# A change to a kernel

A Trainium2 kernel in raw Bass. Each change is traced through the code before it is run; then its result is given, and at the end why.

## The inputs

From the reference program:

~~~python
kernel_name = 'mk_xattn_seq_d1_seqx_r8_5d478d'
_drawn_inputs = setup_inputs
def setup_inputs(seed: int=0):
    np.random.seed(seed)
    _w = jnp.asarray
    def _rec_inputs():
        import jax
        import jax.numpy as jnp
        _rk = jax.random.key(seed)
        x = -0.0002928 + 1 * jax.random.normal(jax.random.fold_in(_rk, 1), (1, 1024, 128), jnp.float32)
        _lenS = 1024 - jax.random.randint(jax.random.fold_in(_rk, 7), (1,), 0, max(1, 1024 // 4) + 1, jnp.int32)
        _lenS2 = 6404 - jax.random.randint(jax.random.fold_in(_rk, 8), (1,), 0, max(1, 6404 // 4) + 1, jnp.int32)
        _ctx_1024P = jax.random.normal(jax.random.fold_in(_rk, 11), (1, 16, 128), jnp.float32)
        _ctx_1024c = jax.random.dirichlet(jax.random.fold_in(_rk, 511), 0.3 * jnp.ones((16,), jnp.float32), (1, 6404))
        _ctx_1024t = jnp.einsum('bsk,bkd->bsd', _ctx_1024c, _ctx_1024P)
        _ctx_1024t = _ctx_1024t * jax.lax.rsqrt(jnp.mean(jnp.square(_ctx_1024t)) + 1e-12) * 0.953939
        ctx_1024 = -1.39393e-06 + 0.999914 * (_ctx_1024t + 0.3 * jax.random.normal(jax.random.fold_in(_rk, 611), (1, 6404, 128), jnp.float32))
        return (x, ctx_1024)
    x, ctx_1024 = _rec_inputs()
    def _L0_xattn_setup():
        import jax, jax.numpy as jnp
        import numpy as np
        N_HEADS, D_MODEL, D_K, D_V = (16, 128, 64, 64)
        B, S = (2, 256)
        key = jax.random.key(seed)
        k = jax.random.split(key, 7)
        s = 1.0 / np.sqrt(D_MODEL)
        return {'input_Q': jax.random.normal(k[0], (B, S, D_MODEL), jnp.float32), 'input_K': jax.random.normal(k[1], (B, S, D_MODEL), jnp.float32), 'input_V': jax.random.normal(k[2], (B, S, D_MODEL), jnp.float32), 'W_Q': jax.random.normal(k[3], (D_MODEL, N_HEADS * D_K), jnp.float32) * s, 'W_K': jax.random.normal(k[4], (D_MODEL, N_HEADS * D_K), jnp.float32) * s, 'W_V': jax.random.normal(k[5], (D_MODEL, N_HEADS * D_V), jnp.float32) * s, 'W_O': jax.random.normal(k[6], (N_HEADS * D_V, D_MODEL), jnp.float32) * s}
    _L0_xattn_all = _L0_xattn_setup()
    _L0_xattn_in = {k: v for k, v in _L0_xattn_all.items() if k in ('W_Q', 'W_K', 'W_V', 'W_O')}
    del _L0_xattn_all
    return {'x': x, 'ctx_1024': ctx_1024, 'L0_xattn_W_Q': _L0_xattn_in['W_Q'], 'L0_xattn_W_K': _L0_xattn_in['W_K'], 'L0_xattn_W_V': _L0_xattn_in['W_V'], 'L0_xattn_W_O': _L0_xattn_in['W_O']}
def setup_inputs(seed=0):
    import zlib
    import numpy as np
    out = dict(_drawn_inputs(seed))
    spreads = {}
    factors = {}
    for name, (base, spread) in spreads.items():
        noise = np.random.default_rng([zlib.crc32(name.encode()), seed]).standard_normal(out[name].shape)
        drawn = base * np.exp(spread * noise) if base else spread * noise
        out[name] = jnp.asarray(drawn.astype(out[name].dtype))
    for name, factor in factors.items():
        out[name] = (out[name] * factor).astype(out[name].dtype)
    return out
~~~

## The kernel

This version passes the check below.

~~~python
import concourse.bass as bass
from concourse import mybir
from contextlib import ExitStack
F32 = mybir.dt.float32
I32 = mybir.dt.int32
ALU = mybir.AluOpType
ACT = mybir.ActivationFunctionType
AX = mybir.AxisListType
def cross_attention_kernel(nc: bass.Bass, xT: bass.AP, x: bass.AP, ctxT: bass.AP, w_q: bass.AP,
                           w_k: bass.AP, w_v: bass.AP, w_o: bass.AP, out: bass.AP):
    D, NQ = xT.shape
    NK = ctxT.shape[1]
    HD = w_q.shape[1]
    DH = 64
    PAIRS = HD // (2 * DH)
    SCALE = float(DH) ** -0.5
    P = 128
    QH = 512
    NQH = NQ // QH
    QT = NQ // P
    PASSES = PAIRS * NQH
    CHUNKS = -(-NK // P)
    LAST_KEYS = NK - (CHUNKS - 1) * P
    UNITS = PASSES * CHUNKS
    BLOCK = 4
    BK = BLOCK * P
    FULL_BLOCKS = NK // BK
    TAIL_KEYS = NK - FULL_BLOCKS * BK
    TAIL_CHUNKS = CHUNKS - FULL_BLOCKS * BLOCK
    TAIL_COLS = TAIL_CHUNKS * P
    BLOCKS = FULL_BLOCKS + 1
    KEY_COLS = CHUNKS * P
    TAIL_AT = FULL_BLOCKS * BK
    AHEAD = 2
    RING = 4
    EPS = 1e-5
    WARM_UP = 2
    SUM_MOST, SUM_LEAST = 1e20, 1e-20
    INV_PIECES = 2
    INV_STEPS = (3, 5)
    LIMIT_STEPS = (7, 9)
    assert NQH == 2 and BLOCKS == 13 and TAIL_CHUNKS == 3 and QT == 8
    def work_at(t, c):
        pair, h = t // 2, t % 2
        if c == 0 and t > 0:
            return ("d", t - 1, 0)
        if h == 0:
            if t == 0 and c in (0, 1, 7):
                return {0: ("k", 0, 1), 1: ("v", 0, 1), 7: ("q", 0, 1)}[c]
            if c % 4 == 2 and (c + 6) // 4 < BLOCKS:
                return ("k", pair, (c + 6) // 4)
            if c % 4 == 0 and c >= 4 and (c + 4) // 4 < BLOCKS:
                return ("v", pair, (c + 4) // 4)
        elif pair + 1 < PAIRS and c in (34, 36, 38, 40, 42, 44):
            n = (c - 34) // 2
            return (("q", "q", "k", "v", "k", "v")[n], pair + 1, (0, 1, 0, 0, 1, 1)[n])
        return None
    FIRST = [("k", 0, 0), ("q", 0, 0), ("v", 0, 0)]
    COUNT = {}
    for found in FIRST + [work_at(t, c) for t in range(PASSES) for c in range(CHUNKS)] + [("d", PASSES - 1, 0)]:
        if found is not None:
            COUNT[found] = len(COUNT) + 1
    ctx = ExitStack()
    with ctx:
        def sb(name, shape, dt=F32):
            return ctx.enter_context(nc.sbuf_tensor(name, shape, dt))
        def pb(name, shape):
            return ctx.enter_context(nc.psum_tensor(name, shape, F32))
        def sem(name):
            return ctx.enter_context(nc.semaphore(name))
        xT_sb = sb("xT_sb", [P, NQ])
        x_sb = sb("x_sb", [P, QT, D])
        wo_sb = sb("wo_sb", [P, PAIRS, D])
        wq_sb = sb("wq_sb", [P, HD])
        wk_sb = sb("wk_sb", [P, HD])
        wv_sb = sb("wv_sb", [P, HD])
        ctx_all = sb("ctx_all", [P, KEY_COLS])
        k_all = sb("k_all", [P, KEY_COLS])
        v_all = sb("v_all", [P, CHUNKS, 2 * DH])
        q_sb = sb("q_sb", [P, 2, NQ])
        probs = sb("probs", [P, RING, 2 * QH])
        sums = sb("sums", [P, 2, 2 * QH])
        o_a = sb("o_a", [P, QH])
        o_b = sb("o_b", [P, QH])
        inv_sum = sb("inv_sum", [P, QH])
        limits = sb("limits", [P, 2, PASSES])
        attn = sb("attn", [P, PAIRS, NQ])
        y = sb("y", [P, QT, D])
        stats = sb("stats", [P, QT, 6])
        mean_var = sb("mean_var", [P, QT, 2])
        inv_var = sb("inv_var", [P, QT])
        rstd = sb("rstd", [P, QT])
        ones = sb("ones", [P, DH])
        extremes = sb("extremes", [P, 2])
        in_range = sb("in_range", [P, 2])
        exact = sb("exact", [P, 1])
        use_general = sb("use_general", [1, 1], I32)
        g_row = k_all[:, 0:KEY_COLS]
        g_w = sb("g_w", [P, 3, 2 * DH])
        g_q = sb("g_q", [P, P])
        g_k = sb("g_k", [P, BK])
        g_v = sb("g_v", [P, 2 * DH])
        g_p = sb("g_p", [P, P])
        g_pT = sb("g_pT", [P, P])
        g_acc = sb("g_acc", [P, P])
        g_max = sb("g_max", [P, 1])
        g_bias = sb("g_bias", [P, 1])
        g_sum = sb("g_sum", [P, 1])
        g_inv = sb("g_inv", [P, 1])
        identity = sb("identity", [P, P])
        s_ps = pb("s_ps", [P, 2, 2 * QH])
        o_ps = pb("o_ps", [P, 2, QH])
        w_ps = pb("w_ps", [P, 2, QH])
        kq_ps, v_ps = w_ps[:, 0, :], w_ps[:, 1, :]
        y_ps = [s_ps[:, 0, 0:D], s_ps[:, 0, QH:QH + D], s_ps[:, 1, 0:D], s_ps[:, 1, QH:QH + D],
                o_ps[:, 0, 0:D], o_ps[:, 1, 0:D], w_ps[:, 0, 0:D], w_ps[:, 1, 0:D]]
        x_loaded = [sem(f"x_loaded{i}") for i in range(NQH)]
        xres_loaded = sem("xres_loaded")
        ctx_loaded = [sem(f"ctx_loaded{i}") for i in range(BLOCKS)]
        first_w_loaded = {kind: sem(f"first_w{kind}_loaded") for kind in "kqv"}
        rest_w_loaded = sem("rest_w_loaded")
        zeros_ready = sem("zeros_ready")
        consts_ready = sem("consts_ready")
        work_done = sem("work_done")
        work_half = sem("work_half")
        work_ready = sem("work_ready")
        scores_ready = sem("scores_ready")
        probs_ready = sem("probs_ready")
        sums_done = sem("sums_done")
        pv_done = sem("pv_done")
        o_a_ready = sem("o_a_ready")
        o_b_ready = sem("o_b_ready")
        o_added = sem("o_added")
        inv_ready = sem("inv_ready")
        limits_done = sem("limits_done")
        norm_done = sem("norm_done")
        last_norm_done = sem("last_norm_done")
        y_done = sem("y_done")
        y_taken = sem("y_taken")
        ln_step = sem("ln_step")
        table_loaded = sem("table_loaded")
        inv_var_ready = sem("inv_var_ready")
        rstd_ready = sem("rstd_ready")
        ln_done = sem("ln_done")
        stored = sem("stored")
        identity_ready = sem("identity_ready")
        range_step = sem("range_step")
        exact_ready = sem("exact_ready")
        exact_counted = sem("exact_counted")
        choice_ready = sem("choice_ready")
        g_w_loaded = sem("g_w_loaded")
        g_ctx_loaded = sem("g_ctx_loaded")
        g_q_done = sem("g_q_done")
        g_q_ready = sem("g_q_ready")
        g_k_done = sem("g_k_done")
        g_k_ready = sem("g_k_ready")
        g_s_done = sem("g_s_done")
        g_taken = sem("g_taken")
        g_row_step = sem("g_row_step")
        g_exp_done = sem("g_exp_done")
        g_p_ready = sem("g_p_ready")
        g_vp_done = sem("g_vp_done")
        g_vp_ready = sem("g_vp_ready")
        g_pv_done = sem("g_pv_done")
        g_attn_done = sem("g_attn_done")
        def part(n):
            return slice(n * DH, (n + 1) * DH)
        def cols_in(b):
            return TAIL_COLS if b == FULL_BLOCKS else BK
        def banks_of(found):
            if found == FIRST[1]:
                return [o_ps[:, 0, :], o_ps[:, 1, :]]
            if found == FIRST[2]:
                return [s_ps[:, 1, 0:QH], s_ps[:, 1, QH:2 * QH]]
            return [w_ps[:, 0, :], w_ps[:, 1, :]]
        def target_of(found):
            kind, at, b = found
            if kind == "k":
                return k_all[:, b * BK:b * BK + cols_in(b)], cols_in(b)
            if kind == "v":
                n = cols_in(b) // P
                return v_all[:, b * BLOCK:b * BLOCK + n, :].rearrange("p n d -> p (n d)"), cols_in(b)
            if kind == "q":
                return q_sb[:, at % 2, b * QH:(b + 1) * QH], QH
            return inv_sum[:, :], QH
        G_CHUNKS_TAIL = TAIL_CHUNKS
        TAIL_SLOT = FULL_BLOCKS
        G_BLOCKS = BLOCKS
        G_TAKES = G_BLOCKS + CHUNKS
        def g_loops(eng, per_pair, per_tile, per_head):
            with eng.Fori(0, PAIRS) as pair:
                per_pair(pair)
                with eng.Fori(0, QT) as t:
                    per_tile(pair, t)
                    for head in range(2):
                        per_head(pair, t, head, 2 * QT * pair + 2 * t + head)
        def g_blocks(eng, body):
            with eng.Fori(0, FULL_BLOCKS) as b:
                body(b, 0)
            body(FULL_BLOCKS, TAIL_SLOT)
        def g_nothing(*_):
            pass
        def if_general(eng, program):
            eng.wait_ge(choice_ready, 1)
            chosen = eng.value_load(use_general[0:1, 0:1], min_val=0, max_val=1)
            with eng.If(chosen > 0):
                program()
        block = ctx.enter_context(nc.Block())
        @block.sync
        def _(sp):
            def load_ctx(b):
                n = TAIL_KEYS if b == FULL_BLOCKS else BK
                sp.dma_start(ctx_all[:, b * BK:b * BK + n], ctxT[:, b * BK:b * BK + n]).then_inc(ctx_loaded[b], 16)
            sp.dma_start(wk_sb[:, 0:2 * DH], w_k[:, 0:2 * DH]).then_inc(first_w_loaded["k"], 16)
            load_ctx(0)
            sp.dma_start(wv_sb[:, 0:2 * DH], w_v[:, 0:2 * DH]).then_inc(first_w_loaded["v"], 16)
            for b in range(1, BLOCKS):
                load_ctx(b)
            for w_sb, w in ((wq_sb, w_q), (wk_sb, w_k), (wv_sb, w_v)):
                sp.dma_start(w_sb[:, 2 * DH:HD], w[:, 2 * DH:HD]).then_inc(rest_w_loaded, 16)
            sp.dma_start(x_sb[:, :, :], x.rearrange("(t p) d -> p t d", p=P)).then_inc(xres_loaded, 16)
            sp.dma_start(wo_sb[:, :, :], w_o.rearrange("(t p) d -> p t d", p=P)).then_inc(xres_loaded, 16)
            def general():
                def load_weights(pair):
                    sp.wait_ge(g_taken, G_TAKES * 2 * QT * pair + 1)
                    for n, w in enumerate((w_q, w_k, w_v)):
                        sp.dma_start(g_w[:, n, :], w[:, bass.ds(pair * 2 * DH, 2 * DH)]).then_inc(g_w_loaded, 16)
                def load_blocks(pair, t, head, n):
                    for taken, step in ((0, 1), (G_BLOCKS, BLOCK)):
                        with sp.Fori(0, FULL_BLOCKS) as b:
                            sp.wait_ge(g_taken, G_TAKES * n + b * step + taken + 1)
                            sp.dma_start(ctx_all[:, 0:BK], ctxT[:, bass.ds(b * BK, BK)]).then_inc(g_ctx_loaded, 16)
                g_loops(sp, load_weights, g_nothing, load_blocks)
            def store(turn):
                for n in range(QT // 2):
                    sp.wait_ge(ln_done, QT * turn + 2 * n + 2)
                    sp.dma_start(out_t[:, 2 * n:2 * n + 2, :], y[:, 2 * n:2 * n + 2, :]).then_inc(stored, 16)
            def general_and_store():
                general()
                store(1)
                sp.wait_ge(stored, 2 * 16 * (QT // 2))
            out_t = out.rearrange("(t p) d -> p t d", p=P)
            store(0)
            sp.wait_ge(stored, 16 * (QT // 2))
            if_general(sp, general_and_store)
        @block.gpsimd
        def _(pool):
            nc.gpsimd.memset(ctx_all[:, NK:KEY_COLS], 0.0).then_inc(consts_ready, 1)
            nc.gpsimd.memset(ones[:, :], 1.0).then_inc(consts_ready, 1)
            nc.gpsimd.memset(identity[:, :], 0.0).then_inc(identity_ready, 1)
            pool.wait_ge(identity_ready, 1)
            nc.gpsimd.affine_select(out=identity[:, :], in_=identity[:, :], compare_op=ALU.not_equal, fill=1.0,
                                    base=0, pattern=[[-1, P]], channel_multiplier=1).then_inc(identity_ready, 1)
            for t in range(PASSES - 1):
                pair, h = t // 2, t % 2
                pool.wait_ge(o_a_ready, t + 1)
                pool.wait_ge(o_b_ready, t + 1)
                nc.gpsimd.tensor_tensor(out=o_b[:, :], in0=o_a[:, :], in1=o_b[:, :], op=ALU.add).then_inc(o_added, 1)
                pool.wait_ge(o_added, t + 1)
                pool.wait_ge(inv_ready, INV_PIECES * (t + 1))
                nc.gpsimd.tensor_tensor(out=attn[:, pair, h * QH:(h + 1) * QH], in0=o_b[:, :], in1=inv_sum[:, :],
                                        op=ALU.mult).then_inc(norm_done, 1)
        @block.tensor
        def _(pe):
            def scores(u):
                t, c = u // CHUNKS, u % CHUNKS
                pair, h = t // 2, t % 2
                if u >= 2:
                    pe.wait_ge(probs_ready, u - 1)
                if u == 0:
                    pe.wait_ge(work_ready, COUNT["q", 0, 0])
                if u == 1:
                    pe.wait_ge(work_ready, COUNT["v", 0, 0])
                if c == 0 and u > 0:
                    pe.wait_ge(work_ready, COUNT["q", pair, h])
                if c % BLOCK == 0 and h == 0:
                    pe.wait_ge(work_ready, COUNT["k", pair, c // BLOCK])
                for half in range(2):
                    for head in range(2):
                        last = nc.tensor.matmul(s_ps[part(half), u % 2, head * QH:(head + 1) * QH],
                                                k_all[part(head), c * P + half * DH:c * P + (half + 1) * DH],
                                                q_sb[part(head), pair % 2, h * QH:(h + 1) * QH], start=True, stop=True)
                last.then_inc(scores_ready, 1)
            def product(u):
                t, c = u // CHUNKS, u % CHUNKS
                if c == 0 and t > 0:
                    pe.wait_ge(o_a_ready, t)
                    pe.wait_ge(o_b_ready, t)
                if c % BLOCK == 0 and t % 2 == 0:
                    pe.wait_ge(work_ready, COUNT["v", t // 2, c // BLOCK])
                pe.wait_ge(probs_ready, u + 1)
                for rows in range(2):
                    for head in range(2):
                        last = nc.tensor.matmul(o_ps[part(head), rows, :], v_all[part(rows), c, part(head)],
                                                probs[part(rows), u % RING, head * QH:(head + 1) * QH],
                                                start=(c == 0), stop=(c == CHUNKS - 1))
                last.then_inc(pv_done, 1)
            def work(found):
                kind, at, b = found
                banks = banks_of(found)
                if found not in FIRST:
                    pe.wait_ge(work_ready, COUNT[found] - 1)
                if kind in "kqv":
                    if at == 0:
                        pe.wait_ge(first_w_loaded[kind], 16)
                    else:
                        pe.wait_ge(rest_w_loaded, 48)
                if kind in "kv" and at == 0:
                    pe.wait_ge(ctx_loaded[b], 16)
                    if b == FULL_BLOCKS:
                        pe.wait_ge(consts_ready, 2)
                if kind == "q" and at == 0:
                    pe.wait_ge(x_loaded[b], 16)
                if kind == "d":
                    pe.wait_ge(sums_done, CHUNKS * (at + 1))
                if kind == "v":
                    for m in range(cols_in(b) // P):
                        for rows in range(2):
                            for half in range(2):
                                at_key = b * BK + m * P + half * DH
                                last = nc.tensor.matmul(banks[rows][part(half), m * P:(m + 1) * P],
                                                        ctx_all[part(rows), at_key:at_key + DH],
                                                        wv_sb[part(rows), at * P:(at + 1) * P], start=True, stop=True)
                    last.then_inc(work_done, 1)
                    return
                for rows in range(2):
                    for head in range(2):
                        if kind == "k":
                            weights = wk_sb[part(rows), at * P + head * DH:at * P + (head + 1) * DH]
                            moving = ctx_all[part(rows), b * BK:b * BK + cols_in(b)]
                        elif kind == "q":
                            weights = wq_sb[part(rows), at * P + head * DH:at * P + (head + 1) * DH]
                            moving = xT_sb[part(rows), b * QH:(b + 1) * QH]
                        else:
                            weights = ones[part(rows), :]
                            moving = sums[part(rows), at % 2, head * QH:(head + 1) * QH]
                        n = target_of(found)[1]
                        last = nc.tensor.matmul(banks[rows][part(head), 0:n], weights, moving, start=True, stop=True)
                last.then_inc(work_done, 1)
            pe.wait_ge(consts_ready, 2)
            pe.wait_ge(zeros_ready, 1)
            for _ in range(WARM_UP):
                nc.tensor.matmul(s_ps[0:DH, 0, 0:QH], ones[:, :], o_a[:, :], start=True, stop=True)
            for found in FIRST:
                work(found)
            for u in range(AHEAD):
                scores(u)
            for u in range(UNITS):
                if u + AHEAD < UNITS:
                    scores(u + AHEAD)
                found = work_at(u // CHUNKS, u % CHUNKS)
                if found is not None:
                    work(found)
                product(u)
            work(("d", PASSES - 1, 0))
            def project_output(t, pairs):
                for pair in pairs:
                    last = nc.tensor.matmul(y_ps[t], attn[:, pair, t * P:(t + 1) * P], wo_sb[:, pair, :],
                                            start=(pair == 0), stop=(pair == PAIRS - 1))
                return last
            pe.wait_ge(xres_loaded, 32)
            pe.wait_ge(norm_done, PASSES - 1)
            pe.wait_ge(probs_ready, UNITS)
            for t in range(QT // 2):
                project_output(t, range(PAIRS)).then_inc(y_done, 1)
            pe.wait_ge(o_added, PASSES)
            for t in (4, 5):
                project_output(t, range(PAIRS - 1))
            pe.wait_ge(work_ready, COUNT["d", PASSES - 1, 0])
            for t in (6, 7):
                project_output(t, range(PAIRS - 1))
            pe.wait_ge(last_norm_done, 1)
            for t in range(QT // 2, QT):
                project_output(t, [PAIRS - 1]).then_inc(y_done, 1)
            pe.wait_ge(y_taken, QT)
            pe.wait_ge(exact_ready, 1)
            nc.tensor.matmul(s_ps[0:1, 0, 0:1], exact[:, :], ones[:, 0:1], start=True, stop=True).then_inc(exact_counted, 1)
            def general():
                pe.wait_ge(identity_ready, 2)
                def queries(pair, t):
                    pe.wait_ge(g_w_loaded, 48 * pair + 48)
                    pe.wait_ge(g_taken, G_TAKES * 2 * QT * pair + G_TAKES * 2 * t + 1)
                    nc.tensor.matmul(kq_ps[:, 0:P], g_w[:, 0, :], xT_sb[:, bass.ds(t * P, P)],
                                     start=True, stop=True).then_inc(g_q_done, 1)
                def head_of_tile(pair, t, head, n):
                    rows = slice(head * DH, (head + 1) * DH)
                    def block_scores(b, slot):
                        if slot != TAIL_SLOT:
                            pe.wait_ge(g_ctx_loaded, n * (32 * FULL_BLOCKS) + b * 16 + 16)
                        pe.wait_ge(g_q_ready, QT * pair + t + 1)
                        pe.wait_ge(g_taken, G_TAKES * n + b + 1)
                        cols, at = (TAIL_COLS, TAIL_AT) if slot == TAIL_SLOT else (BK, 0)
                        nc.tensor.matmul(kq_ps[:, 0:cols], g_w[:, 1, :], ctx_all[:, at:at + cols],
                                         start=True, stop=True).then_inc(g_k_done, 1)
                        pe.wait_ge(g_k_ready, G_BLOCKS * n + b + 1)
                        nc.tensor.matmul(s_ps[:, 0, 0:cols], g_q[rows, :], g_k[rows, 0:cols],
                                         start=True, stop=True).then_inc(g_s_done, 1)
                    g_blocks(pe, block_scores)
                    def block_product(b, slot):
                        if slot != TAIL_SLOT:
                            pe.wait_ge(g_ctx_loaded, n * (32 * FULL_BLOCKS) + b * 16 + (16 * FULL_BLOCKS + 16))
                        for m in range(G_CHUNKS_TAIL if slot == TAIL_SLOT else BLOCK):
                            k = CHUNKS * n + BLOCK * b + m
                            pe.wait_ge(g_p_ready, k + 1)
                            cols = (TAIL_AT if slot == TAIL_SLOT else 0) + m * P
                            nc.tensor.matmul(v_ps[:, 0:2 * DH], ctx_all[:, cols:cols + P], g_w[:, 2, :],
                                             start=True, stop=True)
                            nc.tensor.transpose(kq_ps[:, 0:P], g_p[:, :], identity[:, :]).then_inc(g_vp_done, 1)
                            pe.wait_ge(g_vp_ready, k + 1)
                            nc.tensor.matmul(o_ps[rows, 0, 0:P], g_v[:, rows], g_pT[:, :],
                                             start=True, stop=True).then_inc(g_pv_done, 1)
                    g_blocks(pe, block_product)
                g_loops(pe, g_nothing, queries, head_of_tile)
                pe.wait_ge(g_attn_done, 2 * QT * PAIRS)
                for t in range(QT):
                    project_output(t, range(PAIRS)).then_inc(y_done, 1)
            if_general(pe, general)
        @block.scalar
        def _(act):
            def exps(u):
                if u >= RING:
                    act.wait_ge(pv_done, u - RING + 1)
                    act.wait_ge(sums_done, u - RING + 1)
                act.wait_ge(scores_ready, u + 1)
                nc.scalar.activation(probs[:, u % RING, :], s_ps[:, u % 2, :], ACT.Exp, scale=SCALE).then_inc(probs_ready, 1)
            def take_half(found):
                target, n = target_of(found)
                if found[0] == "d" and found[1] > 0:
                    act.wait_ge(norm_done, found[1])
                    act.wait_ge(limits_done, 2 * found[1])
                act.wait_ge(work_done, COUNT[found])
                nc.scalar.activation(target, banks_of(found)[0][:, 0:n], ACT.Copy).then_inc(work_half, 1)
            act.dma_start(wq_sb[:, 0:2 * DH], w_q[:, 0:2 * DH]).then_inc(first_w_loaded["q"], 16)
            for h in range(NQH):
                act.dma_start(xT_sb[:, h * QH:(h + 1) * QH], xT[:, h * QH:(h + 1) * QH]).then_inc(x_loaded[h], 16)
            for found in FIRST:
                take_half(found)
            for u in range(AHEAD):
                exps(u)
            for u in range(UNITS):
                t, c = u // CHUNKS, u % CHUNKS
                if u + AHEAD < UNITS:
                    exps(u + AHEAD)
                found = work_at(t, c)
                if found is not None:
                    take_half(found)
                if c == CHUNKS - 1:
                    act.wait_ge(pv_done, u + 1)
                    if t > 0:
                        act.wait_ge(norm_done, t)
                    nc.scalar.activation(o_a[:, :], o_ps[:, 0, :], ACT.Copy).then_inc(o_a_ready, 1)
            take_half(("d", PASSES - 1, 0))
            def general():
                def head_of_tile(pair, t, head, n):
                    def copy_k(b, slot):
                        cols = TAIL_COLS if slot == TAIL_SLOT else BK
                        act.wait_ge(g_k_done, G_BLOCKS * n + b + 1)
                        nc.scalar.activation(g_k[:, 0:cols], kq_ps[:, 0:cols], ACT.Copy).then_inc(g_k_ready, 1)
                    g_blocks(act, copy_k)
                    act.wait_ge(g_row_step, 5 * n + 2)
                    nc.scalar.activation(g_row[:, 0:NK], g_row[:, 0:NK], ACT.Exp, bias=g_bias[:, 0:1], scale=SCALE,
                                         accum_out=g_sum[:, 0:1]).then_inc(g_exp_done, 1)
                    def copy_vp(b, slot):
                        for m in range(G_CHUNKS_TAIL if slot == TAIL_SLOT else BLOCK):
                            act.wait_ge(g_vp_done, CHUNKS * n + BLOCK * b + m + 1)
                            nc.scalar.activation(g_v[:, :], v_ps[:, 0:2 * DH], ACT.Copy)
                            nc.scalar.activation(g_pT[:, :], kq_ps[:, 0:P], ACT.Copy).then_inc(g_vp_ready, 1)
                    g_blocks(act, copy_vp)
                g_loops(act, g_nothing, g_nothing, head_of_tile)
            def roots(turn):
                for n in range(QT // 2):
                    act.wait_ge(inv_var_ready, QT // 2 * turn + n + 1)
                    ts = slice(2 * n, 2 * n + 2)
                    nc.scalar.activation(rstd[:, ts], inv_var[:, ts], ACT.Sqrt).then_inc(rstd_ready, 1)
            def general_and_roots():
                general()
                roots(1)
            act.wait_ge(consts_ready, 2)
            nc.scalar.activation(rstd[:, 0:1], ones[:, 0:1], ACT.Sqrt).then_inc(table_loaded, 1)
            act.wait_ge(table_loaded, 1)
            roots(0)
            if_general(act, general_and_roots)
        @block.vector
        def _(dve):
            nc.vector.memset(o_a[:, :], 0.0).then_inc(zeros_ready, 1)
            def add_half(found):
                target, n = target_of(found)
                dve.wait_ge(work_half, COUNT[found])
                nc.vector.tensor_tensor(out=target, in0=target, in1=banks_of(found)[1][:, 0:n],
                                        op=ALU.add).then_inc(work_ready, 1)
            def add_sums(u):
                t, c = u // CHUNKS, u % CHUNKS
                rows = LAST_KEYS if c == CHUNKS - 1 else P
                dve.wait_ge(probs_ready, u + 1)
                if c == 0:
                    nc.vector.tensor_copy(sums[:, t % 2, :], probs[:, u % RING, :]).then_inc(sums_done, 1)
                else:
                    dve.wait_ge(sums_done, u)
                    nc.vector.tensor_tensor(out=sums[0:rows, t % 2, :], in0=sums[0:rows, t % 2, :],
                                            in1=probs[0:rows, u % RING, :], op=ALU.add).then_inc(sums_done, 1)
            def invert_sums(t, n):
                w = QH // INV_PIECES
                dve.wait_ge(work_ready, COUNT["d", t, 0])
                nc.vector.reciprocal(inv_sum[:, n * w:(n + 1) * w], inv_sum[:, n * w:(n + 1) * w]).then_inc(inv_ready, 1)
            def find_limit(t, n):
                dve.wait_ge(inv_ready, INV_PIECES * (t + 1))
                nc.vector.tensor_reduce(out=limits[:, n, t:t + 1], in_=inv_sum[:, :], axis=AX.X,
                                        op=(ALU.add, ALU.min)[n]).then_inc(limits_done, 1)
            for found in FIRST:
                add_half(found)
            for u in range(AHEAD):
                add_sums(u)
            for u in range(UNITS):
                t, c = u // CHUNKS, u % CHUNKS
                if c == CHUNKS - 1 and t < PASSES - 1:
                    dve.wait_ge(pv_done, u + 1)
                    if t > 0:
                        dve.wait_ge(norm_done, t)
                    nc.vector.tensor_copy(o_b[:, :], o_ps[:, 1, :]).then_inc(o_b_ready, 1)
                if u + AHEAD < UNITS:
                    add_sums(u + AHEAD)
                found = work_at(t, c)
                if found is not None:
                    add_half(found)
                if t > 0 and c in INV_STEPS:
                    invert_sums(t - 1, INV_STEPS.index(c))
                if t > 0 and c in LIMIT_STEPS:
                    find_limit(t - 1, LIMIT_STEPS.index(c))
            last = PASSES - 1
            dve.wait_ge(o_a_ready, PASSES)
            dve.wait_ge(pv_done, UNITS)
            nc.vector.tensor_tensor(out=o_a[:, :], in0=o_a[:, :], in1=o_ps[:, 1, :], op=ALU.add).then_inc(o_added, 1)
            add_half(("d", last, 0))
            for n in range(INV_PIECES):
                invert_sums(last, n)
            dve.wait_ge(o_added, PASSES)
            dve.wait_ge(inv_ready, INV_PIECES * PASSES)
            nc.vector.tensor_tensor(out=attn[:, PAIRS - 1, QH:NQ], in0=o_a[:, :], in1=inv_sum[:, :],
                                    op=ALU.mult).then_inc(last_norm_done, 1)
            def layer_norm(turn):
                STEPS = 5
                for n in range(QT // 2):
                    before = STEPS * (QT // 2 * turn + n)
                    tiles = (2 * n, 2 * n + 1)
                    for t in tiles:
                        dve.wait_ge(y_done, QT * turn + t + 1)
                        nc.vector.tensor_tensor(out=y[:, t, :], in0=y_ps[t], in1=x_sb[:, t, :],
                                                op=ALU.add).then_inc(y_taken, 1)
                    for t in tiles:
                        dve.wait_ge(y_taken, QT * turn + t + 1)
                        nc.vector.bn_stats(stats[:, t, :], y[:, t, :]).then_inc(ln_step, 1)
                    for m, t in enumerate(tiles):
                        dve.wait_ge(ln_step, before + m + 1)
                        nc.vector.bn_aggr(mean_var[:, t, :], stats[:, t, :]).then_inc(ln_step, 1)
                    dve.wait_ge(ln_step, before + 4)
                    ts = slice(2 * n, 2 * n + 2)
                    nc.vector.tensor_scalar(out=inv_var[:, ts], in0=mean_var[:, ts, 1], scalar1=EPS, scalar2=None,
                                            op0=ALU.add).then_inc(ln_step, 1)
                    dve.wait_ge(ln_step, before + 5)
                    nc.vector.reciprocal(inv_var[:, ts], inv_var[:, ts]).then_inc(inv_var_ready, 1)
                    dve.wait_ge(rstd_ready, QT // 2 * turn + n + 1)
                    for t in tiles:
                        nc.vector.tensor_scalar(out=y[:, t, :], in0=y[:, t, :], scalar1=mean_var[:, t, 0:1],
                                                scalar2=rstd[:, t:t + 1], op0=ALU.subtract,
                                                op1=ALU.mult).then_inc(ln_done, 1)
            dve.wait_ge(xres_loaded, 32)
            layer_norm(0)
            for n in range(2):
                find_limit(last, n)
            dve.wait_ge(limits_done, 2 * PASSES)
            for n, extreme in enumerate((ALU.add, ALU.min)):
                nc.vector.tensor_reduce(out=extremes[:, n:n + 1], in_=limits[:, n, :], axis=AX.X,
                                        op=extreme).then_inc(range_step, 1)
            dve.wait_ge(range_step, 2)
            for n, (bound, within) in enumerate(((1 / SUM_LEAST, ALU.is_lt), (1 / SUM_MOST, ALU.is_ge))):
                nc.vector.tensor_scalar(out=in_range[:, n:n + 1], in0=extremes[:, n:n + 1], scalar1=bound, scalar2=None,
                                        op0=within).then_inc(range_step, 1)
            dve.wait_ge(range_step, 4)
            nc.vector.tensor_tensor(out=exact[:, :], in0=in_range[:, 0:1], in1=in_range[:, 1:2],
                                    op=ALU.mult).then_inc(exact_ready, 1)
            dve.wait_ge(exact_counted, 1)
            nc.vector.tensor_scalar(out=use_general[:, :], in0=s_ps[0:1, 0, 0:1], scalar1=P - 0.5, scalar2=None,
                                    op0=ALU.is_lt).then_inc(choice_ready, 1)
            def general():
                dve.wait_ge(norm_done, PASSES - 1)
                dve.sem_inc(g_taken, 1)
                nc.vector.memset(g_row[:, NK:KEY_COLS], 0.0)
                def queries(pair, t):
                    dve.wait_ge(g_q_done, QT * pair + t + 1)
                    nc.vector.tensor_copy(g_q[:, :], kq_ps[:, 0:P]).then_inc(g_q_ready, 1)
                def head_of_tile(pair, t, head, n):
                    rows = slice(head * DH, (head + 1) * DH)
                    def take_scores(b, slot):
                        cols = TAIL_KEYS if slot == TAIL_SLOT else BK
                        dve.wait_ge(g_s_done, G_BLOCKS * n + b + 1)
                        nc.vector.tensor_copy(g_row[:, bass.ds(b * BK, cols)], s_ps[:, 0, 0:cols]).then_inc(g_taken, 1)
                    g_blocks(dve, take_scores)
                    dve.wait_ge(g_taken, G_TAKES * n + (G_BLOCKS + 1))
                    nc.vector.tensor_reduce(out=g_max[:, :], in_=g_row[:, 0:NK], axis=AX.X,
                                            op=ALU.max).then_inc(g_row_step, 1)
                    dve.wait_ge(g_row_step, 5 * n + 1)
                    nc.vector.tensor_scalar(out=g_bias[:, :], in0=g_max[:, :], scalar1=-SCALE, scalar2=None,
                                            op0=ALU.mult).then_inc(g_row_step, 1)
                    dve.wait_ge(g_exp_done, n + 1)
                    nc.vector.reciprocal(g_inv[:, :], g_sum[:, :]).then_inc(g_row_step, 1)
                    dve.wait_ge(g_row_step, 5 * n + 3)
                    nc.vector.tensor_scalar(out=g_row[:, 0:NK], in0=g_row[:, 0:NK], scalar1=g_inv[:, 0:1], scalar2=None,
                                            op0=ALU.mult).then_inc(g_row_step, 1)
                    dve.wait_ge(g_row_step, 5 * n + 4)
                    nc.vector.memset(g_acc[rows, :], 0.0).then_inc(g_row_step, 1)
                    def take_products(b, slot):
                        for m in range(G_CHUNKS_TAIL if slot == TAIL_SLOT else BLOCK):
                            nc.vector.tensor_copy(g_p[:, :], g_row[:, bass.ds(b * BK + m * P, P)]).then_inc(g_p_ready, 1)
                            dve.wait_ge(g_row_step, 5 * n + 5)
                            dve.wait_ge(g_pv_done, CHUNKS * n + BLOCK * b + m + 1)
                            dve.wait_ge(g_taken, G_TAKES * n + BLOCK * b + (G_BLOCKS + m + 1))
                            nc.vector.tensor_tensor(out=g_acc[rows, :], in0=g_acc[rows, :], in1=o_ps[rows, 0, 0:P],
                                                    op=ALU.add).then_inc(g_taken, 1)
                    g_blocks(dve, take_products)
                    dve.wait_ge(g_taken, G_TAKES * n + (G_TAKES + 1))
                    nc.vector.tensor_copy(attn[rows, bass.ds(pair, 1), bass.ds(t * P, P)].rearrange("p a q -> p (a q)"),
                                          g_acc[rows, :]).then_inc(g_attn_done, 1)
                g_loops(dve, g_nothing, queries, head_of_tile)
            def general_and_norm():
                general()
                dve.wait_ge(stored, 16 * (QT // 2))
                layer_norm(1)
            if_general(dve, general_and_norm)
def kernel(**inputs):
    import numpy as np
    import concourse.bacc as bacc
    from concourse import mybir as mb
    from concourse.bass_utils import run_bass_kernel_spmd
    x = np.asarray(inputs["x"])[0]
    context = np.asarray(inputs["ctx_1024"])[0]
    arrays = {
        "in_xT": np.ascontiguousarray(x.T),
        "in_x": np.ascontiguousarray(x),
        "in_ctxT": np.ascontiguousarray(context.T),
        "in_wq": np.ascontiguousarray(inputs["L0_xattn_W_Q"]),
        "in_wk": np.ascontiguousarray(inputs["L0_xattn_W_K"]),
        "in_wv": np.ascontiguousarray(inputs["L0_xattn_W_V"]),
        "in_wo": np.ascontiguousarray(inputs["L0_xattn_W_O"]),
    }
    nc = bacc.Bacc("TRN2", target_bir_lowering=False, num_devices=1)
    args = [nc.dram_tensor(n, a.shape, mb.dt.from_np(a.dtype), kind="ExternalInput").ap() for n, a in arrays.items()]
    out = nc.dram_tensor("out_0", x.shape, mb.dt.from_np(x.dtype), kind="ExternalOutput").ap()
    cross_attention_kernel(nc, *args, out)
    r = run_bass_kernel_spmd(nc, [arrays], core_ids=[0])
    return r.results[0]["out_0"].reshape(1, *x.shape)
~~~

## The check

Each version is built for the chip and then run in the instruction-level simulator with its race detector on. The run must end, and the outputs must be finite and agree with the reference within bounds. A version can fail by a data race, a semaphore race, a deadlock, NaN or inf, wrong values, a read of memory that it has not written, or a refusal by the build. The simulator fills memory that was never written with NaN and refuses most reads of bytes that still belong to an earlier tile. The race detector takes semaphore waits and drains, with what follows from them, as order. Queue order serves between TensorE's matmuls and transposes, except in the row-tile case below; on another engine it does not order a compute instruction's write after an earlier compute instruction's read, whatever the distance. It also counts as data races, when nothing orders them, two engines on one PSUM bank and 32-partition quadrant, reads included; two matmuls from different row tiles of one tiling mode into one bank and quadrant; and two Pool instructions in which different Q7 cores both read or both write the same 16 partitions, the cores being counted from each operand's start partition. A wait on an engine's compute instruction covers its earlier compute instructions. Most reads of SBUF or PSUM bytes last written under another tensor's name are refused, padding included.

## Change 1, to the kernel above

~~~diff
--- before.py
+++ after.py
@@ -34,7 +34,7 @@
     AHEAD = 2
     RING = 4
     EPS = 1e-5
-    WARM_UP = 2
+    WARM_UP = 3
     SUM_MOST, SUM_LEAST = 1e20, 1e-20
     INV_PIECES = 2
     INV_STEPS = (3, 5)
@@ -55,7 +55,8 @@
             n = (c - 34) // 2
             return (("q", "q", "k", "v", "k", "v")[n], pair + 1, (0, 1, 0, 0, 1, 1)[n])
         return None
-    FIRST = [("k", 0, 0), ("q", 0, 0), ("v", 0, 0)]
+    FIRST = [("a", 0, 0), ("q", 0, 0), ("k", 0, 0), ("v", 0, 0)]
+    WHOLE = FIRST[:2]
     COUNT = {}
     for found in FIRST + [work_at(t, c) for t in range(PASSES) for c in range(CHUNKS)] + [("d", PASSES - 1, 0)]:
         if found is not None:
@@ -116,6 +117,7 @@
                 o_ps[:, 0, 0:D], o_ps[:, 1, 0:D], w_ps[:, 0, 0:D], w_ps[:, 1, 0:D]]
         x_loaded = [sem(f"x_loaded{i}") for i in range(NQH)]
         xres_loaded = sem("xres_loaded")
+        chunk_loaded = sem("chunk_loaded")
         ctx_loaded = [sem(f"ctx_loaded{i}") for i in range(BLOCKS)]
         first_w_loaded = {kind: sem(f"first_w{kind}_loaded") for kind in "kqv"}
         rest_w_loaded = sem("rest_w_loaded")
@@ -168,15 +170,22 @@
         def cols_in(b):
             return TAIL_COLS if b == FULL_BLOCKS else BK
         def banks_of(found):
+            if found == FIRST[0]:
+                return [o_ps[:, 1, :]]
             if found == FIRST[1]:
+                return [o_ps[:, 0, :]]
+            if found == FIRST[3]:
                 return [o_ps[:, 0, :], o_ps[:, 1, :]]
-            if found == FIRST[2]:
-                return [s_ps[:, 1, 0:QH], s_ps[:, 1, QH:2 * QH]]
             return [w_ps[:, 0, :], w_ps[:, 1, :]]
+        def first_key(found):
+            return P if found == FIRST[2] else 0
         def target_of(found):
             kind, at, b = found
+            if kind == "a":
+                return k_all[:, 0:P], P
             if kind == "k":
-                return k_all[:, b * BK:b * BK + cols_in(b)], cols_in(b)
+                skip = first_key(found)
+                return k_all[:, b * BK + skip:b * BK + cols_in(b)], cols_in(b) - skip
             if kind == "v":
                 n = cols_in(b) // P
                 return v_all[:, b * BLOCK:b * BLOCK + n, :].rearrange("p n d -> p (n d)"), cols_in(b)
@@ -212,7 +221,8 @@
                 n = TAIL_KEYS if b == FULL_BLOCKS else BK
                 sp.dma_start(ctx_all[:, b * BK:b * BK + n], ctxT[:, b * BK:b * BK + n]).then_inc(ctx_loaded[b], 16)
             sp.dma_start(wk_sb[:, 0:2 * DH], w_k[:, 0:2 * DH]).then_inc(first_w_loaded["k"], 16)
-            load_ctx(0)
+            sp.dma_start(ctx_all[:, 0:P], ctxT[:, 0:P]).then_inc(chunk_loaded, 16)
+            sp.dma_start(ctx_all[:, P:BK], ctxT[:, P:BK]).then_inc(ctx_loaded[0], 16)
             sp.dma_start(wv_sb[:, 0:2 * DH], w_v[:, 0:2 * DH]).then_inc(first_w_loaded["v"], 16)
             for b in range(1, BLOCKS):
                 load_ctx(b)
@@ -269,11 +279,12 @@
                     pe.wait_ge(probs_ready, u - 1)
                 if u == 0:
                     pe.wait_ge(work_ready, COUNT["q", 0, 0])
-                if u == 1:
-                    pe.wait_ge(work_ready, COUNT["v", 0, 0])
+                    pe.wait_ge(work_half, COUNT["q", 0, 0])
                 if c == 0 and u > 0:
                     pe.wait_ge(work_ready, COUNT["q", pair, h])
-                if c % BLOCK == 0 and h == 0:
+                if u == 1:
+                    pe.wait_ge(work_ready, COUNT["k", 0, 0])
+                if u > 0 and c % BLOCK == 0 and h == 0:
                     pe.wait_ge(work_ready, COUNT["k", pair, c // BLOCK])
                 for half in range(2):
                     for head in range(2):
@@ -298,6 +309,21 @@
             def work(found):
                 kind, at, b = found
                 banks = banks_of(found)
+                if kind == "a":
+                    pe.wait_ge(first_w_loaded["k"], 16)
+                    pe.wait_ge(chunk_loaded, 16)
+                    nc.tensor.matmul(banks[0][:, 0:P], wk_sb[:, 0:P], ctx_all[:, 0:P],
+                                     start=True, stop=True).then_inc(work_done, 1)
+                    return
+                if found in WHOLE:
+                    pe.wait_ge(first_w_loaded["q"], 16)
+                    pe.wait_ge(x_loaded[0], 16)
+                    nc.tensor.matmul(banks[0][:, :], wq_sb[:, 0:P], xT_sb[:, 0:QH],
+                                     start=True, stop=True).then_inc(work_done, 1)
+                    return
+                if found == FIRST[3]:
+                    pe.wait_ge(work_half, COUNT["q", 0, 0])
+                    pe.wait_ge(work_ready, COUNT["q", 0, 0])
                 if found not in FIRST:
                     pe.wait_ge(work_ready, COUNT[found] - 1)
                 if kind in "kqv":
@@ -327,7 +353,7 @@
                     for head in range(2):
                         if kind == "k":
                             weights = wk_sb[part(rows), at * P + head * DH:at * P + (head + 1) * DH]
-                            moving = ctx_all[part(rows), b * BK:b * BK + cols_in(b)]
+                            moving = ctx_all[part(rows), b * BK + first_key(found):b * BK + cols_in(b)]
                         elif kind == "q":
                             weights = wq_sb[part(rows), at * P + head * DH:at * P + (head + 1) * DH]
                             moving = xT_sb[part(rows), b * QH:(b + 1) * QH]
@@ -340,11 +366,12 @@
             pe.wait_ge(consts_ready, 2)
             pe.wait_ge(zeros_ready, 1)
             for _ in range(WARM_UP):
-                nc.tensor.matmul(s_ps[0:DH, 0, 0:QH], ones[:, :], o_a[:, :], start=True, stop=True)
-            for found in FIRST:
+                nc.tensor.matmul(s_ps[0:DH, 0, 0:QH // 2], ones[:, :], o_a[:, 0:QH // 2], start=True, stop=True)
+            for found in FIRST[:3]:
                 work(found)
-            for u in range(AHEAD):
-                scores(u)
+            scores(0)
+            work(FIRST[3])
+            scores(1)
             for u in range(UNITS):
                 if u + AHEAD < UNITS:
                     scores(u + AHEAD)
@@ -429,14 +456,18 @@
                     act.wait_ge(norm_done, found[1])
                     act.wait_ge(limits_done, 2 * found[1])
                 act.wait_ge(work_done, COUNT[found])
+                if found in WHOLE:
+                    n = n // 2
+                    target = target[:, 0:n]
                 nc.scalar.activation(target, banks_of(found)[0][:, 0:n], ACT.Copy).then_inc(work_half, 1)
             act.dma_start(wq_sb[:, 0:2 * DH], w_q[:, 0:2 * DH]).then_inc(first_w_loaded["q"], 16)
             for h in range(NQH):
                 act.dma_start(xT_sb[:, h * QH:(h + 1) * QH], xT[:, h * QH:(h + 1) * QH]).then_inc(x_loaded[h], 16)
-            for found in FIRST:
+            for found in FIRST[:3]:
                 take_half(found)
-            for u in range(AHEAD):
-                exps(u)
+            exps(0)
+            take_half(FIRST[3])
+            exps(1)
             for u in range(UNITS):
                 t, c = u // CHUNKS, u % CHUNKS
                 if u + AHEAD < UNITS:
@@ -485,6 +516,10 @@
             nc.vector.memset(o_a[:, :], 0.0).then_inc(zeros_ready, 1)
             def add_half(found):
                 target, n = target_of(found)
+                if found in WHOLE:
+                    dve.wait_ge(work_done, COUNT[found])
+                    nc.vector.tensor_copy(target[:, n // 2:n], banks_of(found)[0][:, n // 2:n]).then_inc(work_ready, 1)
+                    return
                 dve.wait_ge(work_half, COUNT[found])
                 nc.vector.tensor_tensor(out=target, in0=target, in1=banks_of(found)[1][:, 0:n],
                                         op=ALU.add).then_inc(work_ready, 1)
~~~

### Trace

1. The hunks, in order.
- `WARM_UP` goes from 2 to 3.
- `FIRST` gains `("a", 0, 0)` and is reordered to a, q, k, v; `WHOLE = FIRST[:2]`; `COUNT` is renumbered.
- A new semaphore, `chunk_loaded`.
- `banks_of`: "a" gets `o_ps[:, 1, :]`, the first "q" gets `o_ps[:, 0, :]`, the first "v" gets both `o_ps` banks, the first "k" gets `w_ps`. `first_key` and `target_of` give "a" `k_all[:, 0:128]` and the first "k" `k_all[:, 128:512]`.
- `load_ctx(0)` becomes two DMAs: columns 0:128 on `chunk_loaded`, 128:512 on `ctx_loaded[0]`.
- `scores`: a `work_half` wait at u = 0; the u = 1 wait moves from "v" to "k"; the block wait skips u = 0.
- `work`: one full-array matmul each for "a" and the first "q"; two waits for the first "v".
- The moving operand of "k" starts at `first_key`.
- The warm-up is 256 columns wide; TensorE order is a, q, k, `scores(0)`, v, `scores(1)`.
- `take_half` copies the first half of the columns for `WHOLE` items; ScalarE order is a, q, k, `exps(0)`, v, `exps(1)`.
- `add_half` copies the second half for `WHOLE` items after a wait on `work_done`.

2. Counts. `COUNT` is a = 1, q = 2, k = 3, v = 4, and the first loop item `("k", 0, 1)` is 5. Each item still raises `work_done`, `work_half` and `work_ready` once, in that order on each engine, since VectorE runs `for found in FIRST: add_half(found)`. The wait `pe.wait_ge(work_ready, COUNT[found] - 1)` is 4 for item 5, and stays relative up to the last item `("d", 15, 0)`.

3. Banks. `s_ps` is 2 × 1024 fp32, 8 KiB, four banks. `o_ps[:, 0, :]` and `o_ps[:, 1, :]` are 512 fp32 each, 2 KiB, one bank apiece; `w_ps` is the same. No allocation changes size.

4. Shapes and legality. "a": stationary `wk_sb[:, 0:128]`, moving `ctx_all[:, 0:128]`, output `o_ps[:, 1, 0:128]` on 128 partitions. "q": `wq_sb[:, 0:128]` against `xT_sb[:, 0:512]`, output 512 columns, exactly one bank. First "k": moving `ctx_all[part(rows), 128:512]`, n = 512 − 128 = 384, target `k_all[:, 128:512]`. The warm-up writes `s_ps[0:64, 0, 0:256]` from `o_a[:, 0:256]`, zeroed before `zeros_ready`. The new VectorE copy has one fp32 PSUM input and an SBUF output. Nothing here invites a refusal.

5. Loads. Are columns 0:128 of `ctx_all` landed for each reader? "a" waits on `chunk_loaded` ≥ 16 and `first_w_loaded["k"]` ≥ 16. The first "k" waits on `ctx_loaded[0]` and reads 128:512 only. The first "v" reads 0:512 and waits on `ctx_loaded[0]`, while `pe.wait_ge(chunk_loaded, 16)` stands earlier in the same TensorE stream. Each semaphore carries a single DMA, so 16 means that all of it landed.

6. Item "a" on ScalarE. `act.wait_ge(work_done, COUNT[found])` is `work_done` ≥ 1. Then `n = n // 2` is 64, and the activation reads `banks_of(found)[0][:, 0:n]`, which is `o_ps[:, 1, 0:64]` on all 128 partitions.

7. Item "a" on VectorE. `dve.wait_ge(work_done, COUNT[found])` is also `work_done` ≥ 1. The copy reads `banks_of(found)[0][:, n // 2:n]`, which is `o_ps[:, 1, 64:128]` on all 128 partitions: the bank of step 6, all four quadrants.

8. Does anything order these two reads? VectorE's stream so far is `memset(o_a)` and the `work_done` wait. The branch ends in `return` before `dve.wait_ge(work_half, COUNT[found])`, the line that puts VectorE behind ScalarE for the other items. ScalarE's stream so far is three `dma_start` calls and the `work_done` wait, with no wait on `work_ready`. `work_done` = 1 comes from the "a" matmul, whose waits lead back to two DMAs, the Pool memsets and VectorE's memset, none of them after either copy. The Trainium skill, "PSUM — Partial Sum Buffer", states that a ScalarE read and a VectorE read of one bank and quadrant collide even at disjoint columns, and the check counts reads of that kind as a data race. The two copies are released by the same increment and have no order between them.

9. Item "q" repeats this. Both engines wait on `work_done` ≥ 2; ScalarE reads `o_ps[:, 0, 0:256]` and VectorE reads `o_ps[:, 0, 256:512]`. A second unordered pair, met after the first.

10. SBUF targets of those copies. `k_all[:, 0:64]` and `k_all[:, 64:128]` are disjoint, as are `q_sb[:, 0, 0:256]` and `q_sb[:, 0, 256:512]`. `scores(0)` waits on `work_ready` ≥ 2 and `work_half` ≥ 2, which covers all four writes. It reads `k_all` columns 0:128 only. `scores(1)` reads 128:256 behind `work_ready` ≥ 3, and u = 2, 3 follow it on TensorE. At u = 4 the block wait names `COUNT["k", 0, 1]` = 5; at u = 102 (pair 1, c = 0) it still fires because u > 0.

11. First "v" overwriting `o_ps`. It waits on `work_half` ≥ 2 and `work_ready` ≥ 2, so both banks have been read out and the full-array writes have completed. `product(0)` then writes `o_ps` after `pe.wait_ge(work_ready, COUNT["v", 0, 0])` = 4; that add followed `work_half` ≥ 4, so both reads of "v" are complete.

12. The removed u = 1 wait on "v". It guarded `s_ps[:, 1, :]`, which "v" no longer uses, so `scores(1)` is the first writer of those banks. The warm-up bank is next written by `scores(0)`, whose waits follow from `work_done` = 2, and a wait on a TensorE instruction covers the earlier ones.

13. A deadlock? `exps(0)` needs `scores_ready` ≥ 1, which needs only the "a" and "q" copies. ScalarE's `take_half(v)` needs `work_done` ≥ 4, which needs those same copies. VectorE's `add_half(v)` needs `work_half` ≥ 4 and precedes `add_sums(0)`; the first ScalarE wait on `sums_done` is in `exps(4)`, long after `take_half(v)`. Every wait can be met.

14. Values. A contraction over all 128 rows equals the sum of the two 64-row halves, and output partitions 0:64 and 64:128 hold heads 0 and 1 as `part(head)` expects. The arithmetic is unchanged.

15. Weighing. The build should accept the kernel, and counts, loads and values hold. The pair in step 8 has no ordering edge on any schedule and is reached at the first evacuation, before step 9's. The forecast is a data race: ScalarE and VectorE both reading bank `o_ps[:, 1, :]` after `work_done` reaches 1.

Verdict before the run: it fails with a data race (chance of passing: 3 in 100).

### Result

The version failed with a data race.

~~~text
PsumBankConflict: PSUM bank conflict (core 0): Activation READ(o_ps) and the earlier DVE READ(o_ps) both use PSUM bank 5, partitions 0-31, and nothing orders them: the earlier instruction is DVE instruction #2 and engine Activation is only synchronized with DVE instructions through #1.
Prior Instruction I-15935 : DVE TensorCopy wait:S[work_done]>=1 out=[dt.float32@k_all_set+64:[[6528, 128], [1, 64]]] in=[dt.float32@o_ps_set+576:[[1024, 128], [1, 64]]]  update:S[work_ready]++1
Current Instruction I-11901 : ACT Activation wait:S[work_done]>=1 out=[dt.float32@k_all_set:[[6528, 128], [1, 64]]] in=[dt.float32@o_ps_set+512:[[1024, 128], [1, 64]], 0, 1, 0] func=ActivationFunctionType.Copy  update:S[work_half]++1
~~~

## Trying a fix

Step 8 found this fault: DVE's copy (in `o_ps_set+576`) and Activation's copy (in `o_ps_set+512`) share bank 5, both waiting only `work_done`>=1. Waiting on `work_half` puts VectorE behind ScalarE, and the shared branch also mends step 9's pair.

~~~diff
--- before.py
+++ after.py
@@ -518,5 +518,5 @@
                 target, n = target_of(found)
                 if found in WHOLE:
-                    dve.wait_ge(work_done, COUNT[found])
+                    dve.wait_ge(work_half, COUNT[found])
                     nc.vector.tensor_copy(target[:, n // 2:n], banks_of(found)[0][:, n // 2:n]).then_inc(work_ready, 1)
                     return
~~~

ScalarE raises `work_half` to 1 and 2 only after its own reads of "a" and "q", so VectorE reads each bank afterwards, and the matmul stays covered through ScalarE's `work_done` wait. ScalarE's first three evacuations need nothing from VectorE, so no cycle arises. No count changes. Meanwhile the engines use different banks: ScalarE moves from 5 to 4, then to `w_ps`. The remaining risk is a second fault hidden behind the first. Chance of passing: 92 in 100.

The patched version passed the check.

The passing run confirms the cure: one `work_half` wait orders both pairs, though "q" was not run without it, nor was the patch run on a chip. It gives up the overlap of each item's two copies; giving the halves separate banks in `banks_of`, with one matmul for each half since a matmul writes one bank only, could keep it. The forecast's "need nothing from VectorE" is false: TensorE's `pe.wait_ge(zeros_ready, 1)` stands on VectorE's memset. No cycle follows, since that memset waits for nothing.

## Why change 1 failed

The deciding rule, in the Trainium skill's "PSUM — Partial Sum Buffer", goes by bank and quadrant, not by address. Before the change, ScalarE read bank `[0]` of an item and VectorE bank `[1]`, and `dve.wait_ge(work_half, COUNT[found])` ordered them as well. On a chip, two such copies that overlap in time can raise `PSUM_COLLISION` and return wrong data (not run).

The trace in hindsight. Step 8 decided it, on the columns of steps 6 and 7. Step 13 is false in saying that `scores_ready` ≥ 1 "needs only the "a" and "q" copies": `scores(0)` also stands behind the first "k" on TensorE, which waits on `ctx_loaded[0]` ≥ 16. A DMA meets that wait, so no cycle follows. The first run bears out step 4, since the build accepted the kernel, and stopped before the "q" pair of step 9. The patched version ran to the end with the loads, counts and matmuls of the change untouched, which agrees with steps 2, 5 and 14; its one changed wait brought no deadlock. Step 14's "The arithmetic is unchanged" holds only up to rounding, since one 128-row contraction replaces two 64-row ones and a VectorE add.

To carry over. When a change splits a PSUM evacuation between ScalarE and VectorE, work out the bank and the 32-partition quadrants of each read. A split by columns inside one bank and quadrant needs an order between the two engines, as any other accesses of two engines there do; a split by bank or by quadrant needs none under this rule.
